# A change to a kernel

A Trainium2 kernel in raw Bass for eight cores. Each change is traced through the code before it is run; then its result is given, and at the end why.

## The inputs

From the reference program:

~~~python
kernel_name = 'mk_seq_preln_d1_jaxref_2048_768c83'
~~~

The reference program's inputs, by name, type and shape, before any split over the cores:

~~~text
L0_attn_hidden_states: float32 [4, 2048, 2048]
L0_attn_Wq_down: float32 [512, 2048]
L0_attn_bq_down: float32 [512]
L0_attn_Wkv_down: float32 [512, 2048]
L0_attn_bkv_down: float32 [512]
L0_attn_Wq_up: float32 [1024, 512]
L0_attn_bq_up: float32 [1024]
L0_attn_Wk_up: float32 [1024, 512]
L0_attn_bk_up: float32 [1024]
L0_attn_Wv_up: float32 [2048, 512]
L0_attn_bv_up: float32 [2048]
L0_attn_Wo: float32 [2048, 2048]
L0_attn_bo: float32 [2048]
L0_ffn_rms_weight: float32 [2048]
L0_ffn_router_w: float32 [2048, 8]
L0_ffn_w_gate: float32 [8, 2048, 1024]
L0_ffn_w_up: float32 [8, 2048, 1024]
L0_ffn_w_down: float32 [8, 1024, 2048]
L0_ffn_sw_gate: float32 [2048, 1024]
L0_ffn_sw_up: float32 [2048, 1024]
L0_ffn_sw_down: float32 [1024, 2048]
~~~

## The kernel

This version passes the check below. Parts that the changes do not touch are left out, as marked.

~~~python
import math
from contextlib import ExitStack
import numpy as np
import concourse.bass as bass
import concourse.mybir as mybir
from concourse.bass_utils import run_bass_kernel_spmd
F32 = mybir.dt.float32
BF16 = mybir.dt.bfloat16
U32 = mybir.dt.uint32
AF = mybir.ActivationFunctionType
ALU = mybir.AluOpType
AX = mybir.AxisListType
P = 128
H = 2048
LAT = 512
QHW = 1024
S = 2048
NTOK = 1024
NE = 8
NB = 31
NR = 23
SKIP = 65536.0
FF = 1024
MAGIC = 1.5 * 2 ** 23
EPS_LN = 1e-5
EPS_RMS = 1e-6
INV2PI = float(np.float32(1.0 / (2 * math.pi)))
TWOPI = float(np.float32(2 * math.pi))
SCL = 1.0 / math.sqrt(128.0)
LNB = math.log(10000.0) / 256.0
SBUF = [
    ("W2", [128, 8192], BF16, 17024),
    ("W1", [128, 8192], BF16, 33408),
    ("W3", [128, 4096], BF16, 189056),
    ("W4", [128, 4096], BF16, 197248),
    ("W5", [128, 8192], BF16, 123520),
    ("x_in", [128, 2048], F32, [49792, 57984, 66176]),
    ("x_ln", [128, 2048], BF16, [74368, 78464, 82560, 86656]),
    ("xT", [128, 8192], BF16, [90752, 107136]),
    ("kv_latT", [128, 2048], BF16, [139904, 144000, 148096, 152192]),
    ("q_latT", [128, 1024], BF16, [205440, 207488, 209536, 211584]),
    ("ck", [128, 2048], F32, [156288, 164480]),
    ("sk", [128, 2048], F32, [172672, 180864]),
    ("ttmp", [128, 2048], F32, 213632),
    ("th", [128, 192], F32, 221824),
    ("sn", [128, 192], F32, 222592),
    ("cs", [128, 192], F32, 223360),
    ("pos96", [128, 96], F32, 224128),
    ("K", [128, 2048], BF16, [17024, 21120, 25216, 29312, 33408, 37504, 41600, 45696, 66176, 70272, 74368, 78464, 82560, 86656, 90752, 94848]),
    ("q", [128, 1024], BF16, [49792, 51840, 53888, 55936, 57984, 60032, 62080, 64128, 98944, 100992, 103040, 105088, 107136, 109184, 111232, 113280]),
    ("ra", [128, 2048], F32, [115328, 213632]),
    ("sq", [128, 512], BF16, [221824, 222848, 223872, 224896]),
    ("V", [128, 8256], BF16, [189056, 205568]),
    ("bv_bc", [128, 512], F32, 222080),
    ("A_T", [128, 1024], BF16, [115328, 117376, 119424, 121472]),
    ("AO", [128, 16384], BF16, 156288),
    ("WoT", [128, 32768], BF16, 17024),
    ("x_ot", [128, 2048], F32, [189056, 197248]),
    ("bo_bc", [128, 2048], F32, 205440),
    ("h", [128, 2048], BF16, [213632, 217728]),
    ("hn", [128, 1024], F32, 221824),
    ("w_bc", [128, 2048], F32, 115328),
    ("hT", [128, 2048], BF16, [156288, 160384, 164480, 168576, 172672, 176768, 180864, 184960]),
    ("gu", [128, 4096], BF16, [123520, 131712, 139904, 148096, 82560, 90752, 98944, 107136]),
    ("dw", [128, 4096], BF16, [17024, 25216, 33408, 41600]),
    ("eo", [128, 2048], F32, [49792, 57984]),
    ("hg", [128, 2048], BF16, [66176, 70272]),
    ("hTr", [128, 2048], BF16, 74368),
    ("t1", [128, 512], F32, [78464, 80512]),
    ("a_tm", [128, 512], BF16, [221824, 222848]),
    ("aT", [128, 512], BF16, [223872, 224896]),
    ("tri", [128, 128], BF16, 205440),
    ("onesq", [128, 128], BF16, 205696),
    ("mx", [128, 8], F32, 205952),
    ("lgs", [128, 64], F32, 205984),
    ("pe", [128, 64], F32, 206240),
    ("rk", [128, 64], F32, 206496),
    ("rg", [128, 64], F32, 206752),
    ("maskf", [128, 64], F32, 207008),
    ("maskb", [128, 64], BF16, 207264),
    ("cmb", [128, 72], BF16, 207392),
    ("cw", [128, 64], F32, 207552),
    ("rkn", [128, 72], F32, 207808),
    ("nb", [128, 8], F32, 208096),
    ("cum", [128, 8], F32, 208128),
    ("sA", [128, 8], F32, 208160),
    ("sB", [128, 8], F32, 208192),
    ("slotA", [128, 8], U32, 208224),
    ("slotB", [128, 8], U32, 208256),
    ("srcA", [128, 16], F32, 208288),
    ("srcB", [128, 16], F32, 208352),
    ("iob", [128, 23], F32, 208416),
    ("io8", [128, 8], F32, 208512),
    ("eb", [128, 23], F32, 208544),
    ("skp", [128, 23], F32, 208640),
    ("eg", [128, 23], F32, 208736),
    ("ixg", [128, 184], U32, 208928),
    ("tabsb", [128, 46], F32, 210048),
    ("wsl", [128, 23], F32, 210240),
    ("tki", [128, 23], U32, 210336),
    ("ident_bf", [128, 128], BF16, 225920),
    ("ones_f32", [128, 128], F32, 226432),
    ("router_sb", [128, 128], BF16, 226944),
    ("selk", [128, 96], BF16, 227200),
    ("sel16", [128, 16], F32, 227392),
    ("bsel", [128, 16], F32, 227456),
    ("bqd", [128, 4], F32, 227520),
    ("bkvd", [128, 4], F32, 227552),
    ("bqup", [128, 8], F32, 227584),
    ("bkup", [128, 8], F32, 227616),
    ("stats6", [128, 24], F32, [227648, 227744]),
    ("mv", [128, 32], F32, 227840),
    ("ln_x", [128, 16], F32, 227968),
    ("rs_x", [128, 16], F32, 228032),
    ("nb_x", [128, 16], F32, 228096),
    ("nmx", [128, 8], F32, 228160),
    ("nm2", [128, 2], F32, 228192),
    ("ebias", [128, 16], F32, 228224),
    ("ifr", [128, 2], F32, 228288),
    ("c_pi2", [128, 1], F32, 228320),
    ("c_eps5", [128, 1], F32, 228352),
    ("r2", [128, 2], F32, [228416, 228448]),
    ("lg", [128, 64], F32, 228480),
    ("c_epsr", [128, 1], F32, 229280),
    ("sc_e", [128, 1], F32, 228832),
    ("sc_f", [128, 1], F32, 228864),
]
SEMS = """g_id g_const g_ident s_ifr v_tab v_ang s_sin g_tb g_tab
v_st v_mv s_ln s_r v_b s_xln t_tr v_tr s_tr t_lat s_lat
t_kq s_kq v_rp g_rp t_nu v_nr v_bd s_bnd v_bsel t_bnd v_ebias
t_v v_v t_s s_exp t_pv v_r2 v_ev
t_w v_w t_op v_op v_bn v_agg s_l2 s_r2 v_f2 g_xb s_hn v_wm t_h s_hs t_rt v_lg
v_nm s_pe g_tri v_rg v_mask t_rk v_rk v_slot v_tok
t_wf t_aT t_hT s_si s_hT s_eo v_a v_aT v_eo""".split()
LOADS = """bqd bkvd bqup bkup bv rmsw pos selk sel16 router w1 w2 w3 w4 w5 wo bo zo zh tab sc rb
x0 x1 x2 xo0 xo1 xs0 xs1 hs0 hs1
gu0 gu1 gu2 gu3 gu4 gu5 gu6 gu7 dw0 dw1 dw2 dw3 hg0 hg1 eo0 eo1""".split()
class Count:
    def __init__(self, h):
        self.h = h
        self.n = 0
    def up(self):
        self.n += 1
        return self.n
class Space:
    pass
def declare(nc, st):
    k = Space()
    d = {}
    def dram(name, shape, dt=F32, kind="ExternalInput"):
        d[name] = nc.dram_tensor(name, list(shape), dt, kind=kind)
    dram("x_perm", [S, H]); dram("pos96", [P, 96]); dram("selk", [P, 96]); dram("sel16", [12, 16])
    dram("wqdT", [H, LAT]); dram("wkvdT", [H, LAT])
    dram("wqupT", [LAT, QHW]); dram("wkupT", [LAT, QHW]); dram("wvupT", [LAT, H])
    dram("woT", [H, H])
    dram("bqd", [P, 4]); dram("bkvd", [P, 4]); dram("bqup", [P, 8]); dram("bkup", [P, 8])
    dram("bv", [1, H]); dram("bo", [1, H])
    dram("rmsw", [1, H]); dram("router", [H, NE])
    dram("rgu", [NE * 1024, 4096]); dram("rdn", [NE * 512, 4096])
    dram("sgu", [1024, 4096]); dram("sdn", [512, 4096])
    dram("zpad", [P, H]); dram("tab0", [NR * P, 2], U32)
    dram("out", [NTOK + P, H], F32, "ExternalOutput")
    dram("hd", [NTOK + P, H], BF16, "Internal"); dram("tab", [NR * P, 2], U32, "Internal")
    k.d = d
    t = {}
    for name, shape, dt, off in SBUF:
        if isinstance(off, list):
            t[name] = [nc.alloc_sbuf_tensor_at(f"{name}{i}", shape, dt, offset=o) for i, o in enumerate(off)]
        else:
            t[name] = nc.alloc_sbuf_tensor_at(name, shape, dt, offset=off)
    k.t = t
    k.PS0 = st.enter_context(nc.psum_tensor("PS0", [P, 2048], F32))
    k.PS1 = st.enter_context(nc.psum_tensor("PS1", [P, 2048], F32))
    k.PS0b = k.PS0.bitcast(BF16)
    k.PS1b = k.PS1.bitcast(BF16)
    k.bank = [k.PS0[:, b * 512:(b + 1) * 512] for b in range(4)] + [k.PS1[:, b * 512:(b + 1) * 512] for b in range(4)]
    k.s = {n: st.enter_context(nc.semaphore(n)) for n in SEMS}
    k.ld = {n: st.enter_context(nc.semaphore("d_" + n)) for n in LOADS}
    return k
def tensor_program(e, k):
    s, ld, t = k.s, k.ld, k.t
    PS0, PS1, PS0b, PS1b = k.PS0, k.PS1, k.PS0b, k.PS1b
    bank = k.bank
    e.wait_ge(s["g_ident"], 1)
    n_lat = 0
    def latent(g, m, W):
        nonlocal n_lat
        b = bank[n_lat % 4]
        if n_lat >= 4:
            e.wait_ge(s["s_lat"], n_lat - 3)
        for kk in range(16):
            mm = e.matmul(b[:, :], W[:, kk * LAT + m * P: kk * LAT + (m + 1) * P],
                          t["xT"][g % 2][:, kk * 512:(kk + 1) * 512], start=(kk == 0), stop=(kk == 15))
        mm.then_inc(s["t_lat"], 1)
        n_lat += 1
    for i in range(20):
        if i < 16:
            e.wait_ge(s["s_xln"], i + 1)
            if i >= 2:
                e.wait_ge(s["v_tr"], i - 1)
                e.wait_ge(s["s_tr"], i - 1)
            for wave in range(2):
                c0 = (i % 2) * 2048 + wave * 1024
                for kk in range(8):
                    c = wave * 8 + kk
                    tr = e.transpose(PS1b[:, c0 + kk * P: c0 + (kk + 1) * P],
                                     t["x_ln"][i % 4][:, c * P:(c + 1) * P], t["ident_bf"][:, :])
                tr.then_inc(s["t_tr"], 1)
        if i >= 4:
            g, m = (i - 4) // 4, i % 4
            if m == 0:
                e.wait_ge(s["v_tr"], 4 * g + 4)
                e.wait_ge(s["s_tr"], 4 * g + 4)
            if g == 0 and m == 0:
                e.wait_ge(ld["w2"], 16)
            latent(g, m, t["W2"])
            if g < 2:
                if g == 0 and m == 0:
                    e.wait_ge(ld["w1"], 16)
                latent(g, m, t["W1"])
    e.wait_ge(ld["w4"], 16)
    e.wait_ge(ld["w3"], 16)
    e.wait_ge(ld["selk"], 16)
    def norms(u):
        ct, j = divmod(u, 4)
        e.wait_ge(s["s_kq"], u + 1)
        if j == 0 and ct >= 2:
            e.wait_ge(s["v_nr"], ct - 1)
        nb = bank[6 + ct % 2]
        e.matmul(nb[0:12, :], t["selk"][:, j * 12:(j + 1) * 12], t["sq"][2 * (u % 2)][:, :],
                 start=(j == 0), stop=False)
        e.matmul(nb[0:12, :], t["selk"][:, (j + 4) * 12:(j + 5) * 12], t["sq"][2 * (u % 2) + 1][:, :],
                 start=False, stop=(j == 3)).then_inc(s["t_nu"], 1)
    for u in range(24):
        ct, j = divmod(u, 4)
        if ct < 4:
            W, lat, c0 = t["W4"], t["kv_latT"], ct * 512
        else:
            W, lat, c0 = t["W3"], t["q_latT"], (ct - 4) * 512
        if u == 0:
            e.wait_ge(s["s_lat"], 24)
        if u >= 3:
            e.wait_ge(s["v_rp"], u - 2)
        for which in range(2):
            jj = j + 4 * which
            for kk in range(4):
                mm = e.matmul(bank[2 * (u % 3) + which][:, :], W[:, kk * QHW + jj * P: kk * QHW + (jj + 1) * P],
                              lat[kk][:, c0:c0 + 512], start=(kk == 0), stop=(kk == 3))
# ... lines 249 to 253 left out
    def values(n):
        grp, tc = divmod(n, 16)
        b = bank[4 + n % 4] if n < 16 else bank[7]
        if n == 0:
            e.wait_ge(ld["w5"], 16)
            e.wait_ge(s["v_rp"], 24)
            e.wait_ge(s["s_kq"], 24)
            e.wait_ge(s["v_nr"], 6)
        if n >= 4:
            e.wait_ge(s["v_v"], n - 3 if n < 16 else n)
        for kk in range(4):
            mm = e.matmul(b[:, :], t["kv_latT"][kk][:, tc * P:(tc + 1) * P],
                          t["W5"][:, kk * H + grp * 512: kk * H + (grp + 1) * 512], start=(kk == 0), stop=(kk == 3))
        mm.then_inc(s["t_v"], 1)
    def scores(g):
        R, jp = divmod(g, 8)
        h, qt = divmod(R, 2)
        if g >= 2:
            e.wait_ge(s["s_exp"], g - 1)
        for kc in (2 * jp, 2 * jp + 1):
            mm = e.matmul(bank[2 * (g % 2) + kc % 2][:, :], t["K"][h][:, kc * P:(kc + 1) * P],
                          t["q"][h][:, qt * 512:(qt + 1) * 512], start=True, stop=True)
        mm.then_inc(s["t_s"], 1)
    def weigh(g):
# ... lines 278 to 282 left out
        for pair in range(2):
# ... lines 284 to 286 left out
            for kc in (2 * jp, 2 * jp + 1):
                for qc in (2 * pair, 2 * pair + 1):
                    o = (qc % 2) * 129
                    a0 = (kc % 2) * 512 + qc * P
                    mm = e.matmul(b[:, o:o + 129], t["A_T"][g % 4][:, a0:a0 + P],
                                  t["V"][(h // 4) % 2][:, (h % 4) * 2064 + kc * 129:(h % 4) * 2064 + (kc + 1) * 129],
                                  start=(kc == 0 and qc % 2 == 0), stop=(kc == 15),
                                  skip_group_check=True)
        mm.then_inc(s["t_pv"], 1)
    for n in range(16):
        values(n)
# ... lines 298 to 309 left out
    def rows_t(j):
        for wave in range(2):
            for kk in range(8):
                c = wave * 8 + kk
                tr = e.transpose(PS1b[:, wave * 1024 + kk * P: wave * 1024 + (kk + 1) * P],
                                 t["AO"][:, j * H + c * P: j * H + (c + 1) * P], t["ident_bf"][:, :])
            tr.then_inc(s["t_w"], 1)
    def h_t(i):
        if i >= 1:
            e.wait_ge(s["v_lg"], i)
        e.wait_ge(s["v_wm"], 2 * i + 2)
        for wave in range(2):
            for kk in range(8):
                c = wave * 8 + kk
                tr = e.transpose(PS1b[:, 2048 + wave * 1024 + kk * P: 2048 + wave * 1024 + (kk + 1) * P],
                                 t["h"][i % 2][:, c * P:(c + 1) * P], t["ident_bf"][:, :])
            tr.then_inc(s["t_h"], 1)
    def logits(i):
        e.wait_ge(s["s_hs"], 2 * i + 2)
        for kk in range(16):
            mm = e.matmul(PS1[:, 1024:1032], t["hT"][i][:, kk * P:(kk + 1) * P],
                          t["router_sb"][:, kk * 8:(kk + 1) * 8], start=(kk == 0), stop=(kk == 15))
        mm.then_inc(s["t_rt"], 1)
    e.wait_ge(s["v_ev"], 64)
    rows_t(0)
    e.wait_ge(ld["wo"], 32)
    e.wait_ge(ld["router"], 16)
    for j in range(8):
        for nsl in range(4):
# ... lines 339 to 367 left out
    for i in range(NB):
        r = i - 8
        nth = 16 if i < 8 else 16 * (i - 6)
        tok = t["hT"][i] if i < 8 else t["hTr"]
        if i == 2:
            e.wait_ge(s["v_rk"], 1)
        for half in range(2):
# ... lines 375 to 380 left out
            for kk in range(16):
# ... lines 382 to 386 left out
                if kk % 4 == 0:
                    e.wait_ge(ld[f"gu{c}"], nth)
                W = t["gu"][c]
                w0 = (kk % 4) * 1024
# ... lines 391 to 398 left out
        if i == 1:
            e.wait_ge(s["v_mask"], 1)
            e.wait_ge(s["g_tri"], 1)
            e.matmul(PS0[:, 512:576], t["tri"][:, :], t["maskb"][:, :], start=True, stop=False)
            e.matmul(PS0[:, 512:576], t["onesq"][:, :], t["cmb"][:, 0:64], start=False, stop=True)
            e.matmul(PS0[:, 576:584], t["onesq"][:, :], t["cmb"][:, 64:72],
                     start=True, stop=True).then_inc(s["t_rk"], 1)
# ... lines 406 to 424 left out
def vector_program(e, k):
    s, ld, t = k.s, k.ld, k.t
    PS0, PS1, PS0b, PS1b = k.PS0, k.PS1, k.PS0b, k.PS1b
    bank = k.bank
    def small_angles():
        tab = Count(s["v_tab"])
        th, sn, cs = t["th"], t["sn"], t["cs"]
        e.wait_ge(ld["pos"], 16)
        e.wait_ge(s["s_ifr"], 1)
        for c in range(2):
            e.tensor_scalar(th[:, c * 96:(c + 1) * 96], t["pos96"][:, :], t["ifr"][:, c:c + 1], None,
                            ALU.mult).then_inc(tab.h, 1)
            tab.up()
        e.wait_ge(tab.h, tab.n)
        e.tensor_scalar(sn[:, :], th[:, :], INV2PI, None, ALU.mult).then_inc(tab.h, 1)
        tab.up()
        e.tensor_scalar(cs[:, :], th[:, :], INV2PI, 0.25, ALU.mult, ALU.add).then_inc(tab.h, 1)
        e.wait_ge(tab.h, tab.up())
        e.tensor_scalar(sn[:, :], sn[:, :], MAGIC, -MAGIC, ALU.add, ALU.add).then_inc(tab.h, 1)
        tab.up()
        e.tensor_scalar(cs[:, :], cs[:, :], MAGIC, -MAGIC, ALU.add, ALU.add).then_inc(tab.h, 1)
        e.wait_ge(tab.h, tab.up())
        e.scalar_tensor_tensor(sn[:, :], sn[:, :], -TWOPI, th[:, :], ALU.mult, ALU.add).then_inc(tab.h, 1)
        tab.up()
        e.scalar_tensor_tensor(cs[:, :], cs[:, :], -TWOPI, th[:, :], ALU.mult, ALU.add).then_inc(tab.h, 1)
        e.wait_ge(tab.h, tab.up())
        e.tensor_scalar(sn[:, :], sn[:, :], 3.141591, -3.141591, ALU.min, ALU.max).then_inc(tab.h, 1)
        tab.up()
        e.tensor_scalar(cs[:, :], cs[:, :], 1.570795, -4.712387, ALU.min, ALU.max).then_inc(tab.h, 1)
        e.wait_ge(tab.h, tab.up())
        e.engine_nop().then_inc(s["v_ang"], 1)
    st = Count(s["v_st"])
    def stats(i):
        buf = t["x_in"][i % 3]
        e.wait_ge(ld[f"x{i % 3}"], 16 * (i // 3 + 1))
        for gi in range(4):
            e.bn_stats(t["stats6"][i % 2][:, gi * 6:(gi + 1) * 6],
                       buf[:, gi * 512:(gi + 1) * 512]).then_inc(st.h, 1)
            st.up()
        e.wait_ge(st.h, st.n)
        e.bn_aggr(t["mv"][:, 2 * i:2 * i + 2],
                  t["stats6"][i % 2][:, :].rearrange("p (g x) -> p g x", x=3)).then_inc(s["v_mv"], 1)
        e.wait_ge(s["v_mv"], i + 1)
    def shift(i):
        e.wait_ge(s["s_r"], i + 1)
        e.scalar_tensor_tensor(t["nb_x"][:, i:i + 1], t["mv"][:, 2 * i:2 * i + 1], -1.0, t["rs_x"][:, i:i + 1],
                               ALU.mult, ALU.mult).then_inc(s["v_b"], 1)
    def half_tr(i):
        e.wait_ge(s["t_tr"], 2 * i + 1)
        g, tc = divmod(i, 4)
        if g >= 2 and tc == 0:
            e.wait_ge(s["t_lat"], 8 if g == 2 else 16)
        e.tensor_copy(t["xT"][g % 2][:, 0:4096].rearrange("p (k c) -> p k c", c=512)[:, :, tc * P:(tc + 1) * P],
                      PS1b[:, (i % 2) * 2048:(i % 2) * 2048 + 1024].rearrange("p (k c) -> p k c", c=P)
                      ).then_inc(s["v_tr"], 1)
# ... lines 480 to 488 left out
    for u in range(24):
        ct, j = divmod(u, 4)
        bias_t = t["bkup"] if ct < 4 else t["bqup"]
        c0 = (ct if ct < 4 else ct - 4) * 512
        ck, sk = t["ck"][j % 2][:, c0:c0 + 512], t["sk"][j % 2][:, c0:c0 + 512]
        A, B = bank[2 * (u % 3)], bank[2 * (u % 3) + 1]
        ra = t["ra"][u % 2]
        if u == 0:
            e.wait_ge(s["g_tab"], 4)
            e.wait_ge(ld["bkup"], 16)
            e.wait_ge(ld["bqup"], 16)
        if u >= 2:
            e.wait_ge(s["g_rp"], u - 1)
# ... lines 502 to 522 left out
    e.wait_ge(s["s_bnd"], 2)
    e.wait_ge(ld["sel16"], 16)
    e.tensor_scalar(t["bsel"][0:12, :], t["sel16"][0:12, :], t["nm2"][0:12, 0:1], -1.01 * SCL,
                    ALU.mult, ALU.mult).then_inc(s["v_bsel"], 1)
    for b in range(2):
# ... lines 528 to 531 left out
    def values(n):
        grp, tc = divmod(n, 16)
        b = bank[4 + n % 4] if n < 16 else bank[7]
        if tc == 0:
            e.wait_ge(ld["bv"], 16 * (grp + 1))
        e.wait_ge(s["t_v"], n + 1)
        e.tensor_tensor(t["V"][grp % 2][:, :].rearrange("p (h x) -> p h x", x=2064)[:, :, tc * 129: tc * 129 + 128],
                        b[:, :].rearrange("p (h x) -> p h x", x=P),
                        t["bv_bc"][:, :].rearrange("p (h x) -> p h x", x=P), ALU.add).then_inc(s["v_v"], 1)
# ... lines 541 to 544 left out
    def settle(R):
        h, qt = divmod(R, 2)
        e.wait_ge(s["t_pv"], 8 * R + 8)
        for pair in range(2):
            b = bank[4 + (2 * R + pair) % 3][:, 0:258].rearrange("p (c x) -> p c x", x=129)
            r2 = t["r2"][pair]
            e.reciprocal(r2[:, :], b[:, :, 128]).then_inc(s["v_r2"], 1)
            e.wait_ge(s["v_r2"], 2 * R + pair + 1)
            a0 = (qt * 4 + 2 * pair) * H
            e.tensor_tensor(t["AO"][:, a0:a0 + 2 * H].rearrange("p (c x) -> p c x", x=H)[:, :, h * P:(h + 1) * P],
                            b[:, :, 0:128], r2[:, :].unsqueeze(2).to_broadcast([P, 2, P]),
                            ALU.mult).then_inc(s["v_ev"], 1)
# ... lines 557 to 563 left out
    def rows_t(j):
        for wave in range(2):
            e.wait_ge(s["t_w"], 2 * j + wave + 1)
            if wave == 0:
                e.wait_ge(s["t_w"], 2 * j + 2)
            e.tensor_copy(t["AO"][:, j * H + wave * 1024: j * H + (wave + 1) * 1024],
                          PS1b[:, wave * 1024:(wave + 1) * 1024]).then_inc(s["v_w"], 1)
    def logits(i):
        e.wait_ge(s["t_rt"], i + 1)
        e.tensor_copy(t["lg"][:, i * 8:(i + 1) * 8], PS1[:, 1024:1032]).then_inc(s["v_lg"], 1)
    rows_t(0)
    bn = Count(s["v_bn"])
    for j in range(8):
# ... lines 577 to 594 left out
        for hf in range(2):
            h0 = hf * 1024
            e.wait_ge(s["s_hn"], 2 * j + hf + 1)
            if hf == 0 and j == 0:
                e.wait_ge(ld["rmsw"], 16)
            if hf == 0 and j >= 2:
                e.wait_ge(s["t_h"], 2 * j - 2)
# ... lines 602 to 606 left out
    def tiles(name):
        return t[name][:, 0:64].rearrange("p (t e) -> p t e", e=8)
    def over_e(name):
        return t[name][:, :].unsqueeze(2).to_broadcast([P, 8, 8])
    def over_t(name):
        return t[name][:, :].unsqueeze(1).to_broadcast([P, 8, 8])
    def less_max():
        e.wait_ge(s["v_lg"], 8)
        e.tensor_reduce(t["mx"][:, :], tiles("lg"), AX.X, ALU.max).then_inc(rg.h, 1)
        e.wait_ge(rg.h, rg.up())
        e.tensor_tensor(tiles("lgs"), tiles("lg"), over_e("mx"), ALU.subtract).then_inc(s["v_nm"], 1)
    def choose():
# ... lines 619 to 621 left out
        for d in range(1, 8):
# ... lines 623 to 627 left out
            e.wait_ge(rg.h, rg.up())
        e.tensor_scalar(t["maskf"][:, :], t["rk"][:, :], 2.0, None, ALU.is_lt).then_inc(rg.h, 1)
        rg.up()
        e.tensor_scalar(t["maskb"][:, :], t["rk"][:, :], 2.0, None, ALU.is_lt).then_inc(rg.h, 1)
        rg.up()
        e.memset(t["cmb"][:, 0:8], 0.0).then_inc(rg.h, 1)
# ... lines 634 to 646 left out
    def place():
# ... lines 648 to 660 left out
        e.wait_ge(rg.h, rg.up())
        e.tensor_scalar(t["nb"][:, :], t["nb"][:, :], 128.0, None, ALU.mult).then_inc(rg.h, 1)
        e.wait_ge(rg.h, rg.up())
        e.tensor_tensor(tiles("rk"), tiles("rkn"), over_t("nb"), ALU.add).then_inc(rg.h, 1)
# ... lines 665 to 690 left out
        rg.up()
        e.tensor_scalar(t["eb"][:, :], t["iob"][:, :], t["cum"][:, 0:1], None, ALU.is_ge).then_inc(rg.h, 1)
        e.wait_ge(rg.h, rg.up())
        for x in range(1, 8):
            e.scalar_tensor_tensor(t["eb"][:, :], t["iob"][:, :], t["cum"][:, x:x + 1], t["eb"][:, :],
                                   ALU.is_ge, ALU.add).then_inc(rg.h, 1)
            e.wait_ge(rg.h, rg.up())
        e.tensor_scalar(t["eb"][:, :], t["eb"][:, :], 7.0, None, ALU.min).then_inc(rg.h, 1)
        e.wait_ge(rg.h, rg.up())
        e.memset(t["skp"][:, 0:1], 0.0).then_inc(rg.h, 1)
        rg.up()
        e.tensor_tensor(t["skp"][:, 1:NR], t["eb"][:, 1:NR], t["eb"][:, 0:NR - 1], ALU.is_equal).then_inc(rg.h, 1)
        e.wait_ge(rg.h, rg.up())
        e.tensor_scalar(t["skp"][:, :], t["skp"][:, :], SKIP, None, ALU.mult).then_inc(rg.h, 1)
        e.wait_ge(rg.h, rg.up())
        e.scalar_tensor_tensor(t["eg"][:, :], t["eb"][:, :], 128.0, t["skp"][:, :], ALU.mult, ALU.add).then_inc(rg.h, 1)
# ... lines 707 to 712 left out
    for i in range(NB):
# ... lines 714 to 729 left out
        if i < 8:
            e.tensor_copy(t["eo"][i % 2][:, 1024:2048], PS1[:, 1024:2048]).then_inc(s["v_eo"], 1)
        else:
            e.tensor_scalar(t["eo"][i % 2][:, 1024:2048], PS1[:, 1024:2048], t["wsl"][:, i - 8:i - 7], None,
                            ALU.mult).then_inc(s["v_eo"], 1)
        if i == 0:
# ... lines 736 to 739 left out
        if i == 5:
            e.wait_ge(ld["rb"], 16)
            tab = t["tabsb"][:, :].rearrange("p (b x) -> p b x", x=2)
            e.tensor_copy(t["wsl"][:, :], tab[:, :, 1]).then_inc(rg.h, 1)
            e.wait_ge(rg.h, rg.up())
            e.tensor_copy(t["tki"][:, :], t["tabsb"].bitcast(U32)[:, :].rearrange("p (b x) -> p b x", x=2)[:, :, 0]).then_inc(s["v_tok"], 1)
def scalar_program(e, k):
    s, ld, t = k.s, k.ld, k.t
# ... lines 748 to 752 left out
    def latents(g, m):
        nonlocal n_lat
        for side in range(2 if g < 2 else 1):
            e.wait_ge(s["t_lat"], n_lat + 1)
            bias_t, out = (t["bkvd"], t["kv_latT"]) if side == 0 else (t["bqd"], t["q_latT"])
            e.activation(out[m][:, g * 512:(g + 1) * 512], bank[n_lat % 4][:, :], AF.Identity,
                         bias=bias_t[:, m:m + 1]).then_inc(s["s_lat"], 1)
            n_lat += 1
    def half_tr(i):
        e.wait_ge(s["t_tr"], 2 * i + 2)
        g, tc = divmod(i, 4)
        if g >= 2 and tc == 0:
            e.wait_ge(s["t_lat"], 8 if g == 2 else 16)
        e.activation(t["xT"][g % 2][:, 4096:8192].rearrange("p (k c) -> p k c", c=512)[:, :, tc * P:(tc + 1) * P],
                     PS1b[:, (i % 2) * 2048 + 1024:(i % 2) * 2048 + 2048].rearrange("p (k c) -> p k c", c=P),
                     AF.Identity).then_inc(s["s_tr"], 1)
    e.wait_ge(ld["bkvd"], 16)
    e.wait_ge(ld["bqd"], 16)
    for i in range(20):
        if i < 16:
# ... lines 773 to 792 left out
    for u in range(24):
        ct, j = divmod(u, 4)
        bias_t = t["bkup"] if ct < 4 else t["bqup"]
        out = t["K"] if ct < 4 else t["q"]
        c0 = (ct if ct < 4 else ct - 4) * 512
        if u == 0:
            e.wait_ge(s["g_tab"], 4)
            e.wait_ge(ld["bkup"], 16)
            e.wait_ge(ld["bqup"], 16)
        e.wait_ge(s["t_kq"], u + 1)
        if u >= 2:
            e.wait_ge(s["t_nu"], u - 1)
        for which in range(2):
# ... lines 806 to 815 left out
    for g in range(256):
        h = g // 16
        e.wait_ge(s["t_s"], g + 1)
        if g >= 4:
            e.wait_ge(s["t_pv"], g - 3)
        e.activation(t["A_T"][g % 4][:, :], PS0[:, (g % 2) * 1024:(g % 2 + 1) * 1024], AF.Exp,
                     bias=t["ebias"][:, h:h + 1], scale=SCL).then_inc(s["s_exp"], 1)
# ... lines 823 to 836 left out
    def h_t(i):
        for wave in range(2):
            e.wait_ge(s["t_h"], 2 * i + wave + 1)
            e.activation(t["hT"][i][:, wave * 1024:(wave + 1) * 1024],
                         PS1b[:, 2048 + wave * 1024: 2048 + (wave + 1) * 1024],
                         AF.Identity).then_inc(s["s_hs"], 1)
# ... lines 843 to 846 left out
    for i in range(NB):
# ... lines 848 to 863 left out
        if r < 0:
            e.activation(t["eo"][i % 2][:, 0:1024], PS1[:, 0:1024], AF.Identity).then_inc(s["s_eo"], 1)
            if i == 0:
                e.wait_ge(s["v_nm"], 1)
                e.activation(t["pe"][:, :], t["lgs"][:, :], AF.Exp).then_inc(s["s_pe"], 1)
        else:
            if r == 0:
                e.wait_ge(s["v_tok"], 1)
            e.activation(t["eo"][i % 2][:, 0:1024], PS1[:, 0:1024], AF.Identity,
                         scale=t["wsl"][:, r:r + 1]).then_inc(s["s_eo"], 1)
def sync_program(e, k):
    s, ld, t, d = k.s, k.ld, k.t, k.d
    e.dma_start(out=t["x_in"][0][:, :], in_=d["x_perm"][0:P, :]).then_inc(ld["x0"], 16)
    e.dma_start(out=t["bkvd"][:, :], in_=d["bkvd"][:, :]).then_inc(ld["bkvd"], 16)
    e.dma_start(out=t["bqd"][:, :], in_=d["bqd"][:, :]).then_inc(ld["bqd"], 16)
    e.dma_start(out=t["pos96"][:, :], in_=d["pos96"][:, :]).then_inc(ld["pos"], 16)
    for i in range(1, 16):
        if i >= 3:
            e.wait_ge(s["s_xln"], i - 2)
        e.dma_start(out=t["x_in"][i % 3][:, :], in_=d["x_perm"][i * P:(i + 1) * P, :]).then_inc(ld[f"x{i % 3}"], 16)
        if i == 3:
            e.dma_start(out=t["bqup"][:, :], in_=d["bqup"][:, :]).then_inc(ld["bqup"], 16)
            e.dma_start(out=t["bkup"][:, :], in_=d["bkup"][:, :]).then_inc(ld["bkup"], 16)
            e.dma_start(out=t["sel16"][0:12, :], in_=d["sel16"][:, :]).then_inc(ld["sel16"], 16)
    e.dma_start(out=d["out"][NTOK:NTOK + P, :], in_=d["zpad"][:, :]).then_inc(ld["zo"], 16)
    e.dma_start(out=d["tab"][:, :], in_=d["tab0"][:, :]).then_inc(ld["tab"], 16)
    for grp in range(4):
        if grp == 0:
            e.wait_ge(s["t_nu"], 24)
        else:
            e.wait_ge(s["v_v"], 16 * grp)
        e.dma_start(out=t["bv_bc"][:, :],
                    in_=d["bv"][0:1, grp * 512:(grp + 1) * 512].partition_broadcast(P)).then_inc(ld["bv"], 16)
    e.wait_ge(s["t_pv"], 192)
    for i in range(2):
        e.dma_start(out=t["x_ot"][i][:, :], in_=d["x_perm"][i * P:(i + 1) * P, :]).then_inc(ld[f"xo{i}"], 16)
    e.wait_ge(s["t_pv"], 256)
    e.dma_start(out=t["bo_bc"][:, :], in_=d["bo"][0:1, :].partition_broadcast(P)).then_inc(ld["bo"], 16)
    e.dma_start(out=t["w_bc"][:, :], in_=d["rmsw"][0:1, :].partition_broadcast(P)).then_inc(ld["rmsw"], 16)
    for j in range(10):
        if 1 <= j <= 8:
            i = j - 1
            e.wait_ge(s["v_wm"], 2 * i + 2)
            e.dma_start(out=d["hd"][i * P:(i + 1) * P, :], in_=t["h"][i % 2][:, :]).then_inc(ld[f"hs{i % 2}"], 16)
        if 1 <= j and j + 1 < 8:
            i = j + 1
            e.wait_ge(s["s_hn"], 2 * j)
            e.wait_ge(ld[f"xs{i % 2}"], 16 * (i // 2))
            e.dma_start(out=t["x_ot"][i % 2][:, :], in_=d["x_perm"][i * P:(i + 1) * P, :]).then_inc(ld[f"xo{i % 2}"], 16)
        if j < 8:
            e.wait_ge(s["v_op"], 4 * j + 4)
            e.dma_start(out=d["out"][j * P:(j + 1) * P, :], in_=t["x_ot"][j % 2][:, :]).then_inc(ld[f"xs{j % 2}"], 16)
    e.wait_ge(ld["sc"], 16 * 16)
    e.dma_start(out=t["tabsb"].bitcast(U32)[:, :].rearrange("p (b x) -> p b x", x=2),
                in_=d["tab"].rearrange("(b p) x -> p b x", p=P)).then_inc(ld["rb"], 16)
def gpsimd_program(e, k):
    s, ld, t, d = k.s, k.ld, k.t, k.d
    e.memset(t["ident_bf"][:, :], 0.0).then_inc(s["g_id"], 1)
    e.iota(t["ifr"][:, :], [[P, 2]], base=0, channel_multiplier=1, allow_small_or_imprecise_dtypes=True)
    e.memset(t["c_eps5"][:, :], 1e-5)
    e.memset(t["c_pi2"][:, :], math.pi / 2)
    e.memset(t["c_epsr"][:, :], EPS_LN * EPS_RMS).then_inc(s["g_const"], 1)
    e.wait_ge(s["g_id"], 1)
    e.affine_select(out=t["ident_bf"][:, :], in_=t["ident_bf"][:, :], pattern=[[-1, P]],
                    compare_op=ALU.not_equal, fill=1.0, base=0, channel_multiplier=1).then_inc(s["g_ident"], 1)
    e.memset(t["ones_f32"][:, :], 1.0)
    e.wait_ge(ld["x0"], 16)
    e.dma_start(out=t["W2"][:, :].rearrange("p (k m) -> p k m", m=LAT),
                in_=d["wkvdT"].rearrange("(k p) m -> p k m", p=P)).then_inc(ld["w2"], 16)
    e.dma_start(out=t["W1"][:, :].rearrange("p (k m) -> p k m", m=LAT),
                in_=d["wqdT"].rearrange("(k p) m -> p k m", p=P)).then_inc(ld["w1"], 16)
    e.wait_ge(s["s_sin"], 2)
    tb = Count(s["g_tb"])
    def wide(name, c, fine):
        if fine:
            return t[name][:, c * 96 + 32:(c + 1) * 96].unsqueeze(1).to_broadcast([P, 32, 64])
        return t[name][:, c * 96:c * 96 + 32].unsqueeze(2).to_broadcast([P, 32, 64])
    def grid(tile):
        return tile[:, :].rearrange("p (a b) -> p a b", b=64)
    def table(c):
        for out, x0, x1, y0, y1, op in ((t["ck"][c], "cs", "cs", "sn", "sn", ALU.subtract),
                                        (t["sk"][c], "sn", "cs", "cs", "sn", ALU.add)):
            e.tensor_tensor(grid(out), wide(x0, c, 0), wide(x1, c, 1), ALU.mult).then_inc(tb.h, 1)
            tb.up()
            e.tensor_tensor(grid(t["ttmp"]), wide(y0, c, 0), wide(y1, c, 1), ALU.mult).then_inc(tb.h, 1)
            e.wait_ge(tb.h, tb.up())
            e.tensor_tensor(out[:, :], out[:, :], t["ttmp"][:, :], op).then_inc(s["g_tab"], 1)
            e.wait_ge(s["g_tab"], 2 * c + (1 if op == ALU.subtract else 2))
    table(0)
    e.wait_ge(s["s_xln"], 9)
    e.dma_start(out=t["W4"][:, :].rearrange("p (k m) -> p k m", m=QHW),
                in_=d["wkupT"].rearrange("(k p) m -> p k m", p=P)).then_inc(ld["w4"], 16)
    e.dma_start(out=t["selk"][:, :], in_=d["selk"][:, :]).then_inc(ld["selk"], 16)
    table(1)
    e.wait_ge(s["s_xln"], 14)
    e.dma_start(out=t["W3"][:, :].rearrange("p (k m) -> p k m", m=QHW),
                in_=d["wqupT"].rearrange("(k p) m -> p k m", p=P)).then_inc(ld["w3"], 16)
    e.dma_start(out=t["W5"][:, :].rearrange("p (k m) -> p k m", m=H),
                in_=d["wvupT"].rearrange("(k p) m -> p k m", p=P)).then_inc(ld["w5"], 16)
    e.dma_start(out=t["router_sb"][:, :].rearrange("p (k e) -> p k e", e=NE),
                in_=d["router"].rearrange("(k p) e -> p k e", p=P)).then_inc(ld["router"], 16)
    for u in range(24):
        ct, j = divmod(u, 4)
        out = t["K"] if ct < 4 else t["q"]
        c0 = (ct if ct < 4 else ct - 4) * 512
        ra = t["ra"][u % 2]
        e.wait_ge(s["v_rp"], u + 1)
        e.tensor_tensor(out[8 + j][:, c0:c0 + 512], ra[:, 0:512], ra[:, 512:1024], ALU.subtract)
        e.tensor_tensor(out[12 + j][:, c0:c0 + 512], ra[:, 1024:1536], ra[:, 1536:2048], ALU.add).then_inc(s["g_rp"], 1)
    e.dma_start(out=d["hd"][NTOK:NTOK + P, :], in_=d["zpad"][:, :]).then_inc(ld["zh"], 16)
    wo = t["WoT"][:, :].rearrange("p (k m) -> p k m", m=H)
    wod = d["woT"].rearrange("(k p) m -> p k m", p=P)
    e.wait_ge(s["t_pv"], 128)
    e.dma_start(out=wo[:, 0:12, :], in_=wod[:, 0:12, :]).then_inc(ld["wo"], 16)
    e.wait_ge(s["t_pv"], 192)
    e.dma_start(out=wo[:, 12:16, :], in_=wod[:, 12:16, :]).then_inc(ld["wo"], 16)
    e.wait_ge(s["t_v"], 64)
    for c in range(4):
        e.dma_start(out=t["gu"][c][:, :], in_=d["sgu"][c * P:(c + 1) * P, :]).then_inc(ld[f"gu{c}"], 16)
    e.wait_ge(s["t_pv"], 256)
    for c in range(4, 8):
        e.dma_start(out=t["gu"][c][:, :], in_=d["sgu"][c * P:(c + 1) * P, :]).then_inc(ld[f"gu{c}"], 16)
    e.wait_ge(ld["bo"], 16)
    for j in range(8):
        e.wait_ge(ld[f"xo{j % 2}"], 16 * (j // 2 + 1))
        e.tensor_add(t["x_ot"][j % 2][:, :], t["x_ot"][j % 2][:, :], t["bo_bc"][:, :]).then_inc(s["g_xb"], 1)
    e.wait_ge(s["t_op"], 32)
    for q in range(4):
        e.dma_start(out=t["dw"][q][:, :], in_=d["sdn"][q * P:(q + 1) * P, :]).then_inc(ld[f"dw{q}"], 16)
    e.wait_ge(s["g_xb"], 8)
    e.memset(t["onesq"][:, :], 1.0)
    e.memset(t["tri"][:, :], 1.0).then_inc(s["g_id"], 1)
    e.wait_ge(s["g_id"], 2)
    e.affine_select(out=t["tri"][:, :], in_=t["tri"][:, :], pattern=[[1, P]],
                    compare_op=ALU.is_gt, fill=0.0, base=0, channel_multiplier=-1)
    e.iota(t["rk"][:, :].rearrange("p (t e) -> p t e", e=8), [[0, 8], [1, 8]], base=0, channel_multiplier=0,
           allow_small_or_imprecise_dtypes=True)
    e.iota(t["iob"][:, :], [[1, NR]], base=0, channel_multiplier=0, allow_small_or_imprecise_dtypes=True)
    e.iota(t["io8"][:, :], [[NE * P, 8]], base=0, channel_multiplier=1, allow_small_or_imprecise_dtypes=True)
    e.iota(t["srcA"].bitcast(U32)[:, :].rearrange("p (t x) -> p t x", x=2)[:, :, 0], [[P, 8]], base=0,
           channel_multiplier=1)
    e.iota(t["srcB"].bitcast(U32)[:, :].rearrange("p (t x) -> p t x", x=2)[:, :, 0], [[P, 8]], base=0,
           channel_multiplier=1).then_inc(s["g_tri"], 1)
    def give(i):
        e.wait_ge(s["s_eo"], i + 1)
        e.wait_ge(s["v_eo"], i + 1)
        if i >= 1:
            e.wait_ge(ld[f"eo{(i - 1) % 2}"], 16 * ((i - 1) // 2 + 1))
        if i < 8:
            e.dma_start(out=d["out"][i * P:(i + 1) * P, :], in_=t["eo"][i % 2][:, :],
                        accum_op=ALU.add).then_inc(ld[f"eo{i % 2}"], 16)
        else:
            e.indirect_dma_start(out=d["out"][:, :],
                                 out_offset=bass.IndirectOffsetOnAxis(ap=t["tki"][:, i - 8:i - 7], axis=0),
                                 in_=t["eo"][i % 2][:, :], in_offset=None,
                                 compute_op=ALU.add).then_inc(ld[f"eo{i % 2}"], 16)
    lim_gu = e.to_reg(NE * 1024 - 1)
    lim_dn = e.to_reg(NE * 512 - 1)
    for c in range(2):
        e.wait_ge(ld[f"xs{c}"], 16 * 4)
    e.wait_ge(ld["zo"], 16)
    for i in range(NB):
        if i >= 1:
            give(i - 1)
        if i == 2:
            e.wait_ge(s["v_slot"], 1)
            e.wait_ge(ld["tab"], 16)
            for tc in range(8):
                for slot, src in ((t["slotA"], t["srcA"]), (t["slotB"], t["srcB"])):
                    e.indirect_dma_start(out=d["tab"][:, :],
                                         out_offset=bass.IndirectOffsetOnAxis(ap=slot[:, tc:tc + 1], axis=0),
                                         in_=src.bitcast(U32)[:, 2 * tc:2 * tc + 2],
                                         in_offset=None).then_inc(ld["sc"], 16)
        if i == 6:
            e.wait_ge(s["v_tok"], 1)
            e.wait_ge(ld["zh"], 16)
            for c in range(2):
                e.wait_ge(ld[f"hs{c}"], 16 * 4)
        n = i + 2
        if 8 <= n < NB:
            if i >= 8:
                e.wait_ge(s["t_hT"], 2 * (i - 8) + 2)
            e.indirect_dma_start(out=t["hg"][n % 2][:, :], out_offset=None, in_=d["hd"][:, :],
                                 in_offset=bass.IndirectOffsetOnAxis(ap=t["tki"][:, n - 8:n - 7], axis=0),
                                 ).then_inc(ld[f"hg{n % 2}"], 16)
        if 8 <= i + 1 < NB:
            b = i + 1 - 8
            for c in range(8):
                e.wait_ge(s["t_wf"], 12 * i + c + 1)
                e.indirect_dma_start(out=t["gu"][c][:, :], out_offset=None, in_=d["rgu"][:, :],
                                     in_offset=bass.IndirectOffsetOnAxis(ap=t["ixg"][:, c * NR + b:c * NR + b + 1], axis=0),
                                     bounds_check=lim_gu, oob_is_err=False).then_inc(ld[f"gu{c}"], 16)
            for q in range(4):
                e.wait_ge(s["t_wf"], 12 * i + 9 + q)
                e.indirect_dma_start(out=t["dw"][q][:, :], out_offset=None, in_=d["rdn"][:, :],
                                     in_offset=bass.IndirectOffsetOnAxis(ap=t["ixg"][:, q * NR + b:q * NR + b + 1], axis=0),
                                     bounds_check=lim_dn, oob_is_err=False).then_inc(ld[f"dw{q}"], 16)
    give(NB - 1)
    e.wait_ge(ld["eo0"], 16 * 16)
    e.wait_ge(ld["eo1"], 16 * 15)
def build():
    nc = bass.Bass("TRN2", target_bir_lowering=False)
    st = ExitStack()
    k = declare(nc, st)
    with nc.Block() as block:
        @block.tensor
        def _(e):
            tensor_program(e, k)
        @block.vector
        def _(e):
            vector_program(e, k)
        @block.scalar
        def _(e):
            scalar_program(e, k)
        @block.sync
        def _(e):
            sync_program(e, k)
        @block.gpsimd
        def _(e):
            gpsimd_program(e, k)
    return nc
def _expert_rows(gate, up):
    n = gate.shape[0]
    both = np.stack([gate.reshape(n, 4, 4, P, 2, 512), up.reshape(n, 4, 4, P, 2, 512)], axis=5)
    return both.transpose(4, 1, 0, 3, 2, 5, 6).reshape(n * 1024, 4096)
def _down_rows(down):
    n = down.shape[0]
    return down.reshape(n, 4, 2, P, H).transpose(1, 0, 3, 2, 4).reshape(n * 512, 4096)
def _host_inputs(args):
    x = np.ascontiguousarray(args["L0_attn_hidden_states"], dtype=np.float32)
    com = {
        "wqdT": np.ascontiguousarray(args["L0_attn_Wq_down"].T),
        "wkvdT": np.ascontiguousarray(args["L0_attn_Wkv_down"].T),
        "wqupT": np.ascontiguousarray(args["L0_attn_Wq_up"].T),
        "wkupT": np.ascontiguousarray(args["L0_attn_Wk_up"].T),
        "wvupT": np.ascontiguousarray(args["L0_attn_Wv_up"].T),
        "woT": np.ascontiguousarray(args["L0_attn_Wo"].T),
        "bqd": np.ascontiguousarray(args["L0_attn_bq_down"].reshape(4, P).T),
        "bkvd": np.ascontiguousarray(args["L0_attn_bkv_down"].reshape(4, P).T),
        "bqup": np.ascontiguousarray(args["L0_attn_bq_up"].reshape(8, P).T),
        "bkup": np.ascontiguousarray(args["L0_attn_bk_up"].reshape(8, P).T),
        "bv": np.ascontiguousarray(args["L0_attn_bv_up"].reshape(1, H)),
        "bo": np.ascontiguousarray(args["L0_attn_bo"].reshape(1, H)),
        "rmsw": np.ascontiguousarray(args["L0_ffn_rms_weight"].reshape(1, H)),
        "router": np.ascontiguousarray(args["L0_ffn_router_w"]),
        "rgu": _expert_rows(np.asarray(args["L0_ffn_w_gate"]), np.asarray(args["L0_ffn_w_up"])),
        "rdn": _down_rows(np.asarray(args["L0_ffn_w_down"])),
        "sgu": _expert_rows(np.asarray(args["L0_ffn_sw_gate"])[None], np.asarray(args["L0_ffn_sw_up"])[None]),
        "sdn": _down_rows(np.asarray(args["L0_ffn_sw_down"])[None]),
        "zpad": np.zeros((P, H), dtype=np.float32),
    }
    for k, v in com.items():
        com[k] = np.ascontiguousarray(v, dtype=np.float32)
    tab0 = np.zeros((NR * P, 2), dtype=np.uint32)
    tab0[:, 0] = NTOK + np.arange(NR * P) % P
    com["tab0"] = tab0
    selk = np.zeros((P, 8, 12), dtype=np.float32)
    sel16 = np.zeros((12, 16), dtype=np.float32)
    for j in range(8):
        selk[:, j, j] = 1.0
        selk[:, j, 8 + j % 4] = 1.0
        sel16[j, j] = 1.0
        sel16[8 + j % 4, 8 + j] = 1.0
    com["selk"], com["sel16"] = selk.reshape(P, 96), sel16
    in_maps = []
    for c in range(8):
        b, qh = c // 2, c % 2
        m = dict(com)
        own, other = qh * NTOK, (1 - qh) * NTOK
        m["x_perm"] = np.concatenate([x[b, own:own + NTOK], x[b, other:other + NTOK]])
        pos = np.concatenate([own + 64 * np.arange(16), other + 64 * np.arange(16), np.arange(64)])
        m["pos96"] = np.tile(pos.astype(np.float32), (P, 1))
        in_maps.append(m)
    return in_maps
_NC_CACHE = [None]
def kernel(**inputs):
    in_maps = _host_inputs(inputs)
    if _NC_CACHE[0] is None:
        _NC_CACHE[0] = build()
    nc = _NC_CACHE[0]
    res = run_bass_kernel_spmd(nc, in_maps, core_ids=list(range(8)))
    out = np.empty((4, S, H), dtype=np.float32)
    for c in range(8):
        b, qh = c // 2, c % 2
        out[b, qh * NTOK:(qh + 1) * NTOK] = np.asarray(res.results[c]["out"])[:NTOK]
    return out
~~~

## The check

Each version is built for the chip and then run in the instruction-level simulator with its race detector on. The run must end, and the outputs must be finite and agree with the reference within bounds. A version can fail by a data race, a semaphore race, a deadlock, NaN or inf, wrong values, a read of memory that it has not written, or a refusal by the build. The simulator fills memory that was never written with NaN and refuses most reads of bytes that still belong to an earlier tile.

## Change 1, to the kernel above

~~~diff
--- before.py
+++ after.py
@@ -19,6 +19,7 @@
 NE = 8
 NB = 31
 NR = 23
+NCAST = 6
 SKIP = 65536.0
 FF = 1024
 MAGIC = 1.5 * 2 ** 23
@@ -132,7 +133,7 @@
 t_w v_w t_op v_op v_bn v_agg s_l2 s_r2 v_f2 g_xb s_hn v_wm t_h s_hs t_rt v_lg
 v_nm s_pe g_tri v_rg v_mask t_rk v_rk v_slot v_tok
 t_wf t_aT t_hT s_si s_hT s_eo v_a v_aT v_eo""".split()
-LOADS = """bqd bkvd bqup bkup bv rmsw pos selk sel16 router w1 w2 w3 w4 w5 wo bo zo zh tab sc rb
+LOADS = """bqd bkvd bqup bkup bv rmsw pos selk sel16 router w1 w2 w3 w4 w5 wo bo zo zh tab sc rb pc0 pc1
 x0 x1 x2 xo0 xo1 xs0 xs1 hs0 hs1
 gu0 gu1 gu2 gu3 gu4 gu5 gu6 gu7 dw0 dw1 dw2 dw3 hg0 hg1 eo0 eo1""".split()
 class Count:
@@ -160,6 +161,7 @@
     dram("sgu", [1024, 4096]); dram("sdn", [512, 4096])
     dram("zpad", [P, H]); dram("tab0", [NR * P, 2], U32)
     dram("out", [NTOK + P, H], F32, "ExternalOutput")
+    dram("gub", [NCAST * 1024, 4096], BF16, "Internal")
     dram("hd", [NTOK + P, H], BF16, "Internal"); dram("tab", [NR * P, 2], U32, "Internal")
     k.d = d
     t = {}
@@ -962,6 +964,11 @@
                 in_=d["wvupT"].rearrange("(k p) m -> p k m", p=P)).then_inc(ld["w5"], 16)
     e.dma_start(out=t["router_sb"][:, :].rearrange("p (k e) -> p k e", e=NE),
                 in_=d["router"].rearrange("(k p) e -> p k e", p=P)).then_inc(ld["router"], 16)
+    def cast(lo, hi):
+        for r in range(lo, hi):
+            if r >= 2:
+                e.wait_ge(ld[f"pc{r % 2}"], 16 * (r // 2))
+            e.dma_start(out=d["gub"][r * P:(r + 1) * P, :], in_=d["rgu"][r * P:(r + 1) * P, :]).then_inc(ld[f"pc{r % 2}"], 16)
     for u in range(24):
         ct, j = divmod(u, 4)
         out = t["K"] if ct < 4 else t["q"]
@@ -970,16 +977,21 @@
         e.wait_ge(s["v_rp"], u + 1)
         e.tensor_tensor(out[8 + j][:, c0:c0 + 512], ra[:, 0:512], ra[:, 512:1024], ALU.subtract)
         e.tensor_tensor(out[12 + j][:, c0:c0 + 512], ra[:, 1024:1536], ra[:, 1536:2048], ALU.add).then_inc(s["g_rp"], 1)
+        if u % 3 == 2:
+            cast(u // 3, u // 3 + 1)
     e.dma_start(out=d["hd"][NTOK:NTOK + P, :], in_=d["zpad"][:, :]).then_inc(ld["zh"], 16)
+    cast(8, 22)
     wo = t["WoT"][:, :].rearrange("p (k m) -> p k m", m=H)
     wod = d["woT"].rearrange("(k p) m -> p k m", p=P)
     e.wait_ge(s["t_pv"], 128)
     e.dma_start(out=wo[:, 0:12, :], in_=wod[:, 0:12, :]).then_inc(ld["wo"], 16)
+    cast(22, 25)
     e.wait_ge(s["t_pv"], 192)
     e.dma_start(out=wo[:, 12:16, :], in_=wod[:, 12:16, :]).then_inc(ld["wo"], 16)
     e.wait_ge(s["t_v"], 64)
     for c in range(4):
         e.dma_start(out=t["gu"][c][:, :], in_=d["sgu"][c * P:(c + 1) * P, :]).then_inc(ld[f"gu{c}"], 16)
+    cast(25, 27)
     e.wait_ge(s["t_pv"], 256)
     for c in range(4, 8):
         e.dma_start(out=t["gu"][c][:, :], in_=d["sgu"][c * P:(c + 1) * P, :]).then_inc(ld[f"gu{c}"], 16)
@@ -987,6 +999,7 @@
     for j in range(8):
         e.wait_ge(ld[f"xo{j % 2}"], 16 * (j // 2 + 1))
         e.tensor_add(t["x_ot"][j % 2][:, :], t["x_ot"][j % 2][:, :], t["bo_bc"][:, :]).then_inc(s["g_xb"], 1)
+        cast(27 + j, 28 + j)
     e.wait_ge(s["t_op"], 32)
     for q in range(4):
         e.dma_start(out=t["dw"][q][:, :], in_=d["sdn"][q * P:(q + 1) * P, :]).then_inc(ld[f"dw{q}"], 16)
@@ -1018,6 +1031,7 @@
                                  in_=t["eo"][i % 2][:, :], in_offset=None,
                                  compute_op=ALU.add).then_inc(ld[f"eo{i % 2}"], 16)
     lim_gu = e.to_reg(NE * 1024 - 1)
+    lim_gub = e.to_reg(NCAST * 1024 - 1)
     lim_dn = e.to_reg(NE * 512 - 1)
     for c in range(2):
         e.wait_ge(ld[f"xs{c}"], 16 * 4)
@@ -1025,6 +1039,8 @@
     for i in range(NB):
         if i >= 1:
             give(i - 1)
+        if i < 6:
+            cast(35 + (NCAST * 8 - 35) * i // 6, 35 + (NCAST * 8 - 35) * (i + 1) // 6)
         if i == 2:
             e.wait_ge(s["v_slot"], 1)
             e.wait_ge(ld["tab"], 16)
@@ -1037,6 +1053,8 @@
         if i == 6:
             e.wait_ge(s["v_tok"], 1)
             e.wait_ge(ld["zh"], 16)
+            e.wait_ge(ld["pc0"], 16 * 4 * NCAST)
+            e.wait_ge(ld["pc1"], 16 * 4 * NCAST)
             for c in range(2):
                 e.wait_ge(ld[f"hs{c}"], 16 * 4)
         n = i + 2
@@ -1050,9 +1068,10 @@
             b = i + 1 - 8
             for c in range(8):
                 e.wait_ge(s["t_wf"], 12 * i + c + 1)
-                e.indirect_dma_start(out=t["gu"][c][:, :], out_offset=None, in_=d["rgu"][:, :],
+                src, lim = (d["gub"], lim_gub) if c < NCAST else (d["rgu"], lim_gu)
+                e.indirect_dma_start(out=t["gu"][c][:, :], out_offset=None, in_=src[:, :],
                                      in_offset=bass.IndirectOffsetOnAxis(ap=t["ixg"][:, c * NR + b:c * NR + b + 1], axis=0),
-                                     bounds_check=lim_gu, oob_is_err=False).then_inc(ld[f"gu{c}"], 16)
+                                     bounds_check=lim, oob_is_err=False).then_inc(ld[f"gu{c}"], 16)
             for q in range(4):
                 e.wait_ge(s["t_wf"], 12 * i + 9 + q)
                 e.indirect_dma_start(out=t["dw"][q][:, :], out_offset=None, in_=d["rdn"][:, :],
~~~

### Trace

**Step 1. The hunks.**
- `NCAST = 6` is a new constant.
- `LOADS` gains `pc0` and `pc1`, two DMA semaphores.
- A DRAM tensor `gub`, `[6144, 4096]` BF16, Internal, is added.
- `cast(lo, hi)` on gpsimd copies 128-row blocks of `rgu` to `gub`, counting on `pc{r % 2}`.
- `cast` is called in the `u` loop, after the `zh` DMA, among the `wo` and `gu` loads, and in the `x_ot` loop.
- `lim_gub` is a register holding 6143.
- The `i` loop casts for `i < 6`, and at `i == 6` waits on `pc0` and `pc1`.
- The `gu` gather takes `gub`/`lim_gub` for `c < 6`, else `rgu`/`lim_gu`.

**Step 2. Names and resources.** `SEMS` has 72 names and `LOADS` had 48, so 122 semaphores now exist against the 256 per core that the Trainium skill gives, of which some are reserved. `k.ld` is built from `LOADS`, so both names exist before use. `dram("gub", ..., BF16, "Internal")` has the form of `hd`. It is 6144 × 8192 bytes, about 50 MB of HBM, beside an `rgu` of 8192 × 16384 bytes, about 134 MB. No SBUF entry changes. The name `gub` meets no SBUF name, since that list forms `gu0` to `gu7`.

**Step 3. Does the cast sequence cover every row exactly once?** In the `u` loop, `u % 3 == 2` holds at u = 2, 5, ..., 23, giving `cast(0,1)` to `cast(7,8)`: r = 0..7. Then `cast(8, 22)`, `cast(22, 25)` and `cast(25, 27)` give 8..26. The `x_ot` loop gives `cast(27 + j, 28 + j)`, j = 0..7: 27..34. In the main loop the bounds are 35 + 13·i//6, parsed left to right as (48 − 35)·i//6: for i = 0..6 these are 35, 37, 39, 41, 43, 45, 48. The last trip covers 45, 46, 47. Together that is 0..47, or 48 × 128 = 6144 rows, the whole of `gub`, with no block written twice.

**Step 4. Can a `pc` wait be met by the wrong increments, or never?** For r = 2 the wait is `pc0 >= 16`, and only r = 0 has been issued on it. For r = 3 it is `pc1 >= 16`, from r = 1. For r = 25 it is `pc1 >= 192`, after the twelve odd blocks 1..23. For r = 47 it is `pc1 >= 368`, after 23 odd blocks. Before each issue, everything issued earlier on that semaphore must have arrived, so each semaphore has at most one DMA in flight. That avoids the two-in-flight-on-one-semaphore hazard which the Trainium skill's DMA page describes. Blocks of opposite parity have separate semaphores and disjoint destination rows. The final targets are 16·4·6 = 384 each; 24 even and 24 odd blocks give exactly 384.

**Step 5. Is a gather from `gub` ordered after all the writes?** The gather sits under `8 <= i + 1 < NB`, so it is first issued at i = 7. At i = 6 gpsimd runs `e.wait_ge(ld["pc0"], 16 * 4 * NCAST)` and the same for `pc1`. The last casts are issued at i = 5. The full counts mean that the data has landed, by the same DMA page, which asks that the issuing engine wait on that semaphore rather than trust queue order. Here gpsimd is both waiter and issuer. Nothing writes `gub` afterwards, so no write-after-read case arises either.

**Step 6. Do the gathered indices select the same data in `gub`?** `_expert_rows` transposes with `(4, 1, 0, 3, 2, 5, 6)`, so rows run as half, a, expert, partition. With c = 4·half + a the row is 1024·c + 128·expert + p. The `io8` iota, `[[NE * P, 8]]` with a channel multiplier of 1, supplies 1024·c + p, and `eg` is 128·eb + skp. The line that combines them into `ixg` is left out (place); the same `ixg` column is used before and after, so only the source layout matters. `gub` row n is `rgu` row n. For c = 5 the greatest unskipped row is 5120 + 896 + 127 = 6143, equal to `lim_gub`. For c = 0 the greatest is 1023. Chunks 6 and 7 start at row 6144 and stay on `rgu` with limit 8191.

**Step 7. Does skipping still work?** `SKIP` adds 65536, above 6143 as it was above 8191, so with `oob_is_err=False` a repeated expert leaves the tile holding its weights, as before. `skp` column 0 is set to 0, so the first routed block loads every chunk.

**Step 8. Operand rules and numbers.** The cast DMA goes F32 to BF16 from gpsimd; the Trainium skill ties a casting DMA to exactly that path. DRAM to DRAM with a cast has the form of the `hd`/`zpad` DMA. The new gather is BF16 to BF16, like the `hg` gather. The value rounds once to BF16 in either version; only the place of rounding moves. `bounds_check=lim` gets a register from `to_reg`, as `lim_gu` did.

**Step 9. Can the blocking waits in gpsimd form a cycle?** Each `pc` wait depends only on a DMA already issued by gpsimd, whose source is an external input and whose destination is a private DRAM tensor. Such a DMA waits for no engine. In the `u` loop, g_rp for that trip is attached to the tensor op before the cast, so vector's `g_rp` wait is delayed at most. In the `x_ot` loop the cast follows the `g_xb` increment. The `sync` loads of `xo` wait on no `pc` semaphore themselves. The routing gate at i = 6 needs `v_tok`, which vector reaches at its i = 5 after `rb`; the casts only lengthen the path. No wait was removed or moved.

**Step 10. Did added delay expose an unordered access elsewhere?** The later issue of `wo`, `gu` and `dw` keeps its preceding `t_pv`, `t_v` and `t_op` waits, and their readers wait on `ld["wo"]`, `ld["router"]` and `ld[f"gu{c}"]`. Each `gu` gather still waits `t_wf >= 12 * i + c + 1` and raises `gu{c}` by 16, so the tensor count `nth = 16 * (i - 6)` is unchanged. The local `src` is rebound in the gather loop, but the `for slot, src` loop at i = 2 has finished by then.

**Step 11. Weighing.** No fault was followed to a failure. The riskiest new access is the first `gub` gather at i = 7, closed by the two waits for 384 at i = 6. The residual doubt lies in the size of the casts and in builder behaviour that is not visible. The forecast is a pass.

Verdict before the run: it passes the check (chance of passing: 94 in 100).

### Result

The version passed the check. It also gave the right result on a Trainium2 chip.

## Why change 1 passed

A near version failed with a semaphore race:

~~~text
SemaphoreRace: Pool (I-13205) waits for semaphore $194 d_pc >= 16, which can be met by Pool (I-13185) (incremented it to 16) and also by Pool (I-13195) (incremented it to 32): on hardware the wait may pass after either.
~~~

From that version to this one:

~~~diff
--- before.py
+++ after.py
@@ -134,5 +134,5 @@
 v_nm s_pe g_tri v_rg v_mask t_rk v_rk v_slot v_tok
 t_wf t_aT t_hT s_si s_hT s_eo v_a v_aT v_eo""".split()
-LOADS = """bqd bkvd bqup bkup bv rmsw pos selk sel16 router w1 w2 w3 w4 w5 wo bo zo zh tab sc rb pc
+LOADS = """bqd bkvd bqup bkup bv rmsw pos selk sel16 router w1 w2 w3 w4 w5 wo bo zo zh tab sc rb pc0 pc1
 x0 x1 x2 xo0 xo1 xs0 xs1 hs0 hs1
 gu0 gu1 gu2 gu3 gu4 gu5 gu6 gu7 dw0 dw1 dw2 dw3 hg0 hg1 eo0 eo1""".split()
@@ -968,6 +968,6 @@
         for r in range(lo, hi):
             if r >= 2:
-                e.wait_ge(ld["pc"], 16 * (r - 1))
-            e.dma_start(out=d["gub"][r * P:(r + 1) * P, :], in_=d["rgu"][r * P:(r + 1) * P, :]).then_inc(ld["pc"], 16)
+                e.wait_ge(ld[f"pc{r % 2}"], 16 * (r // 2))
+            e.dma_start(out=d["gub"][r * P:(r + 1) * P, :], in_=d["rgu"][r * P:(r + 1) * P, :]).then_inc(ld[f"pc{r % 2}"], 16)
     for u in range(24):
         ct, j = divmod(u, 4)
@@ -992,5 +992,4 @@
     for c in range(4):
         e.dma_start(out=t["gu"][c][:, :], in_=d["sgu"][c * P:(c + 1) * P, :]).then_inc(ld[f"gu{c}"], 16)
-    e.wait_ge(s["t_pv"], 256)
     cast(25, 27)
     e.wait_ge(s["t_pv"], 256)
@@ -1055,5 +1054,6 @@
             e.wait_ge(s["v_tok"], 1)
             e.wait_ge(ld["zh"], 16)
-            e.wait_ge(ld["pc"], 16 * 8 * NCAST)
+            e.wait_ge(ld["pc0"], 16 * 4 * NCAST)
+            e.wait_ge(ld["pc1"], 16 * 4 * NCAST)
             for c in range(2):
                 e.wait_ge(ld[f"hs{c}"], 16 * 4)
~~~

The change could most easily have broken at the count that throttles the casts, since two cast DMAs are kept in flight. The near version counted both on `pc`: for r = 2 it waited `16 * (r - 1)` = 16 with r = 0 and r = 1 already issued, and nothing orders their completions. The message says so: `d_pc >= 16` can be met by either of two Pool increments, to 16 or to 32. The wait is r = 2's, since `16 * (r - 1)` is 16 for no other r and the only other `pc` wait is the final 768.

Here `pc{r % 2}` and `16 * (r // 2)` demand every earlier cast of that parity before the next is issued, so each semaphore has one DMA in flight and one meaning per value. The rule is in the message, and the DMA skill page also asks for one semaphore per in-flight slot.

The `gub` gathers start at i = 7. Both waits for 16 * 4 * 6 = 384 at i = 6 cover all 24 casts of each parity, and rows 0 to 6143 are all written. The near version's final 768 also needed all 48 casts, so its race would likely have loosened only the throttle; no chip run of it is shown.

The trace in hindsight. Step 4 decided it: one DMA in flight per `pc` semaphore, then 384 on each; Step 5 joins that to the first gather.

Step 2 is false in two counts. "`LOADS` had 48": the three lines hold 22 + 9 + 16 = 47, and 49 after the change. "122 semaphores now exist": 72 + 49 = 121. Neither reaches the 256 on the core, of which some are reserved.

These numbers recount correctly: blocks 0 to 47, bounds 35 to 48, waits 192 and 368, top row 6143.

Step 10 is loose in one list: `ld["router"]` counts the `router_sb` load, not `wo`, `gu` or `dw`, and the wait of the `dw` readers is not in the printed lines. The change touches neither.

Step 6 names the left-out code that forms `ixg` and rests on its being unchanged. The result settles Step 11's doubts about cast size and the builder: the version built, passed, and was right on a chip.

To carry over. When DMAs are throttled with two in flight, check that each in-flight slot has its own semaphore and that each wait equals the total issued on it so far, or else that every increment a wait does not count is ordered after the wait or after the increments it counts; then, where the first reader may touch rows written through every slot, check that it waits for the full count of every slot.
